# A change to a kernel

A Trainium2 kernel in Tile for eight cores. Each change is traced through the code before it is run; then its result is given, and at the end why.

## The inputs

From the reference program:

~~~python
kernel_name = 'mk_hybrid_d1_jaxref_r4_762c19'
~~~

The reference program's inputs, by name, type and shape, before any split over the cores:

~~~text
L0_attn_a_x: bfloat16 [8, 512, 256]
L0_attn_a_W_in: bfloat16 [256, 1160]
L0_attn_a_W_out: bfloat16 [512, 256]
L0_attn_a_dt_bias: bfloat16 [8]
L0_attn_a_A_log: bfloat16 [8]
L0_attn_a_D_skip: bfloat16 [8]
L0_attn_a_norm_weight: bfloat16 [512]
L0_attn_b_Wq: bfloat16 [256, 256]
L0_attn_b_Wk: bfloat16 [256, 256]
L0_attn_b_Wv: bfloat16 [256, 256]
L0_attn_b_Wb: bfloat16 [256, 8]
L0_attn_b_ln_w: bfloat16 [256]
L0_attn_b_ln_b: bfloat16 [256]
L0_ffn_w1_w: bfloat16 [1024, 256]
L0_ffn_w1_s: bfloat16 [1024]
L0_ffn_w2_w: bfloat16 [1024, 256]
L0_ffn_w2_s: bfloat16 [1024]
L0_ffn_h1_w: bfloat16 [1024, 1024]
L0_ffn_h1_s: bfloat16 [1024]
L0_ffn_h2_w: bfloat16 [1024, 1024]
L0_ffn_h2_s: bfloat16 [1024]
L0_ffn_w3_w: bfloat16 [256, 1024]
L0_ffn_w3_s: bfloat16 [256]
~~~

## The kernel

This version passes the check below.

~~~python
import math
import concourse.bass as bass
from concourse import mybir
BF = mybir.dt.bfloat16
F32 = mybir.dt.float32
ALU = mybir.AluOpType
ACT = mybir.ActivationFunctionType
AX = mybir.AxisListType
CORES = ("core_a", "core_b", "hbm")
GROUPS = [list(range(8))]
def input_shard_spec():
    return {
        "L0_attn_a_x": (CORES, None, None),
        "L0_ffn_w1_w": (CORES, None),
        "L0_ffn_w2_w": (CORES, None),
        "L0_ffn_h1_w": (CORES, None),
        "L0_ffn_h2_w": (CORES, None),
        "L0_ffn_w3_w": (None, CORES),
        "L0_ffn_w1_s": (CORES,),
        "L0_ffn_w2_s": (CORES,),
        "L0_ffn_h1_s": (CORES,),
        "L0_ffn_h2_s": (CORES,),
    }
class K:
    pass
def bc(ap, shape):
    return ap.to_broadcast(shape)
def kernel(tc, ins, outs):
    nc = tc.nc
    with (
        tc.tile_pool(name="const", bufs=1) as cp,
        tc.tile_pool(name="work", bufs=2) as wp,
        tc.tile_pool(name="ps", bufs=1, space=bass.MemoryType.PSUM) as pp,
    ):
        with tc.block(schedule_with_timeline_sim=True):
            _body(tc, nc, ins, outs, cp, wp, pp)
def _body(tc, nc, ins, outs, cp, wp, pp):
    V, S, G, T = nc.vector, nc.scalar, nc.gpsimd, nc.tensor
    I = {k.replace("L0_", ""): v[tuple(slice(None) for _ in v.shape)] for k, v in ins.items()}
    BANKS = {"ffn": 3, "A0": 1, "B0": 1, "A1": 1, "B1": 1, "s": 1}
    def ps(tag, name):
        return pp.tile([128, 512], F32, tag=tag, bufs=BANKS[tag], name=name)
    def tps(tag, name):
        return pp.tile([128, 8, 128], BF, tag=tag, bufs=BANKS[tag], name=name)
    S.preload_act_table_set("natural_log_exp_and_others")
    x_bf = cp.tile([128, 4, 256], BF, name="x_bf")
    xv = I["attn_a_x"].rearrange("b (c p) d -> p (b c) d", p=128)
    for j in range(2):
        nc.sync.dma_start(out=x_bf[:, 2 * j:2 * j + 2], in_=xv[:, 2 * j:2 * j + 2])
    win = cp.tile([128, 2, 1160], BF, name="win")
    winv = I["attn_a_W_in"].rearrange("(k p) n -> p k n", p=128)
    nc.scalar.dma_start(out=win[:, :, 1024:1160], in_=winv[:, :, 1024:1160])
    nc.scalar.dma_start(out=win[:, :, 0:1024], in_=winv[:, :, 0:1024])
    wn = {}
    for nm, cols in (("w1", 256), ("w2", 256), ("h1", 1024), ("h2", 1024)):
        wn[nm] = wp.tile([128, cols], BF, name="n_" + nm, tag="Off") if cols == 1024 else cp.tile([128, cols], BF, name="n_" + nm)
        nc.sync.dma_start(out=wn[nm][:], in_=I["ffn_" + nm + "_w"])
        wn[nm + "s"] = cp.tile([128, 1], BF, name="s_" + nm)
        nc.sync.dma_start(out=wn[nm + "s"][:], in_=I["ffn_" + nm + "_s"].rearrange("(p o) -> p o", o=1))
    wn["w3"] = cp.tile([128, 2, 128], BF, name="n_w3")
    nc.sync.dma_start(out=wn["w3"][:], in_=I["ffn_w3_w"].rearrange("(m p) i -> p m i", p=128))
    wn["w3s"] = cp.tile([128, 2], BF, name="s_w3")
    nc.sync.dma_start(out=wn["w3s"][:], in_=I["ffn_w3_s"].rearrange("(m p) -> p m", p=128))
    alog = cp.tile([128, 8], BF, name="alog")
    nc.scalar.dma_start(out=alog[:], in_=I["attn_a_A_log"].partition_broadcast(128))
    dtb = cp.tile([128, 8], BF, name="dtb")
    nc.scalar.dma_start(out=dtb[:], in_=I["attn_a_dt_bias"].partition_broadcast(128))
    dsk = cp.tile([128, 8], BF, name="dsk")
    nc.sync.dma_start(out=dsk[:], in_=I["attn_a_D_skip"].partition_broadcast(128))
    wout_n = wp.tile([128, 4, 256], BF, name="wout_n", tag="Tb")
    nc.sync.dma_start(out=wout_n[:], in_=I["attn_a_W_out"].rearrange("(k p) n -> p k n", p=128))
    nw = cp.tile([128, 4], BF, name="nw")
    nc.sync.dma_start(out=nw[:], in_=I["attn_a_norm_weight"].rearrange("(k p) -> p k", p=128))
    wqkv = cp.tile([128, 2, 776], BF, name="wqkv")
    for lo, hi, nm in ((0, 256, "Wk"), (256, 264, "Wb"), (264, 520, "Wv"), (520, 776, "Wq")):
        nc.sync.dma_start(out=wqkv[:, :, lo:hi], in_=I["attn_b_" + nm].rearrange("(k p) n -> p k n", p=128))
    lnw = cp.tile([128, 256], BF, name="lnw")
    nc.sync.dma_start(out=lnw[:], in_=I["attn_b_ln_w"].partition_broadcast(128))
    lnb = cp.tile([128, 256], BF, name="lnb")
    nc.sync.dma_start(out=lnb[:], in_=I["attn_b_ln_b"].partition_broadcast(128))
    epsb = cp.tile([128, 1], F32, name="epsb")
    G.memset(epsb[:], 1e-5)
    ident = cp.tile([128, 128], BF, name="ident")
    G.memset(ident[:], 0.0)
    G.affine_select(out=ident[:], in_=ident[:], pattern=[[-1, 128]], compare_op=ALU.not_equal, fill=1.0, base=0, channel_multiplier=1)
    ones32 = cp.tile([128, 128], F32, name="ones32")
    G.memset(ones32[:], 1.0)
    utri = cp.tile([128, 128], F32, name="utri")
    G.affine_select(out=utri[:], in_=ones32[:], pattern=[[1, 128]], compare_op=ALU.is_ge, fill=0.0, base=0, channel_multiplier=-1)
    s3 = cp.tile([96, 32], BF, name="s3")
    G.memset(s3[:], 0.0)
    for m in range(3):
        G.affine_select(out=s3[:], in_=s3[:], pattern=[[-1, 32]], compare_op=ALU.not_equal, fill=1.0, base=-32 * m, channel_multiplier=1)
    freq = cp.tile([128, 16], F32, name="freq")
    for i in range(16):
        V.memset(freq[:, i:i + 1], float(10000.0 ** (-i / 16.0) / (2 * math.pi)))
    hpi = cp.tile([128, 1], F32, name="hpi")
    V.memset(hpi[:], 1.5707960)
    mhalf = cp.tile([128, 16], F32, name="mhalf")
    V.memset(mhalf[:], -0.5)
    maskneg = cp.tile([128, 128], BF, name="maskneg")
    G.memset(maskneg[:], 0.0)
    G.affine_select(out=maskneg[:], in_=maskneg[:], pattern=[[1, 128]], compare_op=ALU.is_ge, fill=-1e30, base=0, channel_multiplier=-1)
    def rstd_of(var_ap, name, stream, scale=1.0):
        t = wp.tile([128, 1], F32, name="ve_" + name, tag="ve_" + stream)
        V.tensor_scalar(out=t[:], in0=var_ap, scalar1=scale, scalar2=1e-5, op0=ALU.mult, op1=ALU.add)
        r = wp.tile([128, 1], F32, name="rs_" + name, tag="rs_" + stream)
        G.tensor_tensor(out=r[:], in0=t[:], in1=mhalf[:, 0:1], op=ALU.pow)
        return r
    def ln_stats(src, name, stream):
        st = wp.tile([128, 6], F32, name="st_" + name, tag="st_" + stream)
        V.bn_stats(out=st[:], in_=src)
        mv = wp.tile([128, 2], F32, name="mv_" + name, tag="mv_" + stream)
        V.bn_aggr(out=mv[:], in_=st[:])
        return mv, rstd_of(mv[:, 1:2], name, stream)
    def norm_T(src, mean, r, name, stream, tag, pool=None):
        xn = wp.tile([128, 256], BF, name="xn_" + name, tag="xn_" + stream)
        V.tensor_scalar(out=xn[:], in0=src, scalar1=mean, scalar2=r, op0=ALU.subtract, op1=ALU.mult)
        p = tps(tag, "trp_" + name)
        for k in range(2):
            T.transpose(p[:, k, :], xn[:, k * 128:(k + 1) * 128], ident[:])
        if pool is not None:
            xT = pool.tile([128, 2, 128], BF, name="xT_" + name)
        else:
            xT = wp.tile([128, 2, 128], BF, name="xT_" + name, tag="xT_" + stream)
        S.copy(out=xT[:], in_=p[:, 0:2, :])
        return xT
    def ln_T(src, name, stream, tag):
        mv, r = ln_stats(src, name, stream)
        return norm_T(src, mv[:, 0:1], r[:], name, stream, tag)
    mva = cp.tile([128, 4, 2], F32, name="mva")
    every = {}
    nblk = {"w1": 2, "w2": 2, "h1": 8, "h2": 8, "w3": 2}
    mine = {n: wp.tile([128, b * 128], BF, name="mine_" + n, tag="NT") if b == 8 else cp.tile([128, b * 128], BF, name="mine_" + n) for n, b in (("w12", 4), ("h1", 8), ("h2", 8), ("w3", 2))}
    for n, b in (("w12", 4), ("h1", 8), ("h2", 8), ("w3", 2)):
        every[n] = cp.tile([128, 8, b * 128], BF, name="ev_" + n)
    sf = {}
    WT = {}
    def scale_w(nm):
        src = wn[nm]
        if nm == "w3":
            for m in range(2):
                V.tensor_scalar_mul(out=src[:, m, :], in0=src[:, m, :], scalar1=sf[nm][:, m:m + 1])
        else:
            V.tensor_scalar_mul(out=src[:], in0=src[:], scalar1=sf[nm][:])
    def tr_w(dst, parts, tag):
        p = tps(tag, "wt_" + dst)
        o = 0
        for nm in parts:
            for j in range(nblk[nm]):
                s_ = wn[nm][:, j, :] if nm == "w3" else wn[nm][:, j * 128:(j + 1) * 128]
                T.transpose(p[:, o, :], s_, ident[:])
                o += 1
        WT[dst] = (p, o)
    def ev_w(dst):
        p, o = WT[dst]
        S.copy(out=mine[dst][:], in_=p[:, 0:o, :].rearrange("p a b -> p (a b)"))
    sz = cp.tile([128, 4, 512], BF, name="sz")
    L = cp.tile([128, 4, 2, 4, 128], BF, name="L")
    for nm in ("w1", "w2", "h1", "h2", "w3"):
        sf[nm] = cp.tile([128, 2 if nm == "w3" else 1], F32, name="sf_" + nm)
        G.tensor_scalar_mul(out=sf[nm][:], in0=wn[nm + "s"][:], scalar1=0.5 if nm == "w2" else 1.0)
    nwf = cp.tile([128, 4], F32, name="nwf")
    G.tensor_copy(out=nwf[:], in_=nw[:])
    wout = cp.tile([128, 4, 256], BF, name="wout")
    dskx = cp.tile([128, 8, 64], BF, name="dskx")
    G.tensor_copy(out=dskx[:], in_=bc(dsk[:].unsqueeze(2), [128, 8, 64]))
    dt = cp.tile([128, 4, 8], F32, name="dt")
    bcs = cp.tile([128, 4, 128], BF, name="bcs")
    rv = cp.tile([128, 4, 2, 2, 16], BF, name="rv")
    rw = cp.tile([128, 4, 2, 2, 16], BF, name="rw")
    cosd = cp.tile([128, 32, 16], BF, name="cosd")
    sind = cp.tile([128, 32, 16], BF, name="sind")
    edec = cp.tile([128, 32], F32, name="edec")
    etot = cp.tile([128, 32], F32, name="etot")
    wdec = cp.tile([128, 32], F32, name="wdec")
    etp = cp.tile([128, 4, 4], F32, name="etp")
    TT = cp.tile([96, 128], BF, name="TT")
    TN = cp.tile([96, 128], BF, name="TN")
    xT = []
    Sst = cp.tile([128, 4, 64], F32, name="Sst")
    Sbd = cp.tile([128, 4, 128], BF, name="Sbd")
    G.memset(Sbd[:], 0.0)
    res = cp.tile([128, 4, 256], F32, name="res")
    last_exp = [None]
    def decay(c, pars=(0, 1)):
        for par in pars:
            lp = ps("ffn", f"lp{c}{par}")
            for hp in range(4):
                q = c * 8 + hp * 2 + par
                T.matmul(lp[:, hp * 128:(hp + 1) * 128], bc(s3[:, q:q + 1], [96, 128]), TN[:], start=(hp == 0), stop=False)
            s3v = s3[:, c * 8:(c + 1) * 8].rearrange("p (a two) -> p a two", two=2)[:, :, par]
            T.matmul(lp[:], TT[:], bc(s3v.unsqueeze(2), [96, 4, 128]), start=False, stop=False)
            T.matmul(lp[:], ident[:], bc(maskneg[:].unsqueeze(1), [128, 4, 128]), start=False, stop=True)
            last_exp[0] = S.activation(out=L[:, c, par].rearrange("p a t -> p (a t)"), in_=lp[:], func=ACT.Exp)
    xs_d, br_d, bT_d = {}, {}, {}
    def mamba_x(c):
        A = f"A{c % 2}"
        xp = ps(A, f"xs{c}")
        for k in range(2):
            T.matmul(xp[:], xT[c][:, k, :], win[:, k, 512:1024], start=(k == 0), stop=(k == 1))
        xdt = wp.tile([128, 8, 64], BF, name=f"xdt{c}", tag="xdt")
        xpv = xp[:].rearrange("p (h n) -> p h n", h=8)
        V.tensor_tensor(out=xdt[:], in0=xpv, in1=bc(dt[:, c, :].unsqueeze(2), [128, 8, 64]), op=ALU.mult)
        xsk = wp.tile([128, 8, 64], BF, name=f"xsk{c}", tag="xsk")
        V.tensor_tensor(out=xsk[:], in0=xpv, in1=dskx[:], op=ALU.mult)
        xs_d[c] = (xdt, xsk)
    def mamba_rot(c, after_first=None):
        br = wp.tile([128, 2, 8, 64], BF, name=f"br{c}", tag="br")
        cc_ = bc(cosd[:, c * 8:(c + 1) * 8].unsqueeze(2), [128, 8, 2, 16])
        ss_ = bc(sind[:, c * 8:(c + 1) * 8].unsqueeze(2), [128, 8, 2, 16])
        t1 = wp.tile([128, 2, 8, 2, 16], BF, name=f"t1{c}", tag="t1")
        t2 = wp.tile([128, 2, 8, 2, 16], BF, name=f"t2{c}", tag="t2")
        for q in range(2):
            (G if c > 1 else V).tensor_tensor(out=t2[:, q], in0=ss_, in1=bc(rw[:, c, q].unsqueeze(1), [128, 8, 2, 16]), op=ALU.mult)
            G.tensor_copy(out=br[:, q, :, 32:64], in_=bc(bcs[:, c, q * 64 + 32:q * 64 + 64].unsqueeze(1), [128, 8, 32]))
        if after_first is not None:
            after_first()
        for q in range(2):
            V.tensor_tensor(out=t1[:, q], in0=cc_, in1=bc(rv[:, c, q].unsqueeze(1), [128, 8, 2, 16]), op=ALU.mult)
            V.tensor_tensor(out=br[:, q, :, 0:32], in0=t1[:, q].rearrange("p h e i -> p h (e i)"), in1=t2[:, q].rearrange("p h e i -> p h (e i)"), op=ALU.add)
        br_d[c] = br
    def mamba_T(c):
        br = br_d[c]
        tp = tps(f"B{c % 2}", f"btp{c}")
        for j in range(8):
            T.transpose(tp[:, j, :], br[:, j // 4, (j % 4) * 2:(j % 4) * 2 + 2, :].rearrange("p h n -> p (h n)"), ident[:])
        bT = wp.tile([128, 2, 4, 128], BF, name=f"bT{c}", tag="bT")
        bT_d[c] = (bT, tp)
    def mamba_bT(c):
        bT, tp = bT_d[c]
        (V.tensor_copy if c == 0 else S.copy)(out=bT[:].rearrange("p q a t -> p (q a) t"), in_=tp[:])
    def mamba_main(c):
        A, B = f"A{c % 2}", f"B{c % 2}"
        xdt, xsk = xs_d[c]
        br, bT = br_d[c], bT_d[c][0]
        M = wp.tile([128, 2, 4, 128], BF, name=f"M{c}", tag="M")
        scp = [ps((A, B)[par], f"sc{c}{par}") for par in range(2)]
        for hp in range(4):
            for par in range(2):
                rows = slice(64 * par, 64 * par + 64)
                T.matmul(scp[par][:, hp * 128:(hp + 1) * 128], bT[rows, 0, hp, :], bT[rows, 1, hp, :], start=True, stop=True)
        for par in range(2):
            V.tensor_tensor(out=M[:, par].rearrange("p a t -> p (a t)"), in0=scp[par][:], in1=L[:, c, par].rearrange("p a t -> p (a t)"), op=ALU.mult)
        if c > 0:
            cd = wp.tile([128, 8, 64], BF, name=f"cd{c}", tag="cd")
            G.tensor_tensor(out=cd[:], in0=br[:, 1], in1=bc(edec[:, c * 8:(c + 1) * 8].unsqueeze(2), [128, 8, 64]), op=ALU.mult)
            tp2 = tps("s", f"cdp{c}")
            for j in range(4):
                T.transpose(tp2[:, j, :], cd[:, 2 * j:2 * j + 2, :].rearrange("p h n -> p (h n)"), ident[:])
            cdT = wp.tile([128, 4, 128], BF, name=f"cdT{c}", tag="cdT")
            S.copy(out=cdT[:], in_=tp2[:, 0:4, :])
        yp = ps(A, f"y{c}")
        T.matmul(yp[:], ident[:], xsk[:].rearrange("p h n -> p (h n)"), start=True, stop=False)
        if c > 0:
            for hp in range(4):
                T.matmul(yp[:, hp * 128:(hp + 1) * 128], cdT[:, hp, :], Sbd[:, hp, :], start=False, stop=False)
        for h in range(8):
            T.matmul(yp[:, h * 64:(h + 1) * 64], M[:, h % 2, h // 2, :], xdt[:, h, :], start=False, stop=(h == 7))
        if c == 0:
            for k in range(4):
                V.tensor_scalar_mul(out=wout[:, k, :], in0=wout_n[:, k, :], scalar1=nwf[:, k:k + 1])
        def state_up():
            xw = wp.tile([128, 8, 64], BF, name=f"xw{c}", tag="xw")
            G.tensor_tensor(out=xw[:], in0=xdt[:], in1=bc(wdec[:, c * 8:(c + 1) * 8].unsqueeze(2), [128, 8, 64]), op=ALU.mult)
            sp_ = ps("s", f"st{c}")
            for hp in range(4):
                T.matmul(sp_[:, hp * 128:(hp + 1) * 128], br[:, 0, 2 * hp:2 * hp + 2, :].rearrange("p h n -> p (h n)"),
                         xw[:, 2 * hp:2 * hp + 2, :].rearrange("p h n -> p (h n)"), start=True, stop=True)
            spv = sp_[:].rearrange("p (a n) -> p a n", a=4)
            if c > 0:
                V.tensor_tensor(out=Sst[:], in0=Sst[:], in1=bc(etp[:, c, :].unsqueeze(2), [128, 4, 64]), op=ALU.mult)
                V.tensor_add(out=Sst[0:64], in0=spv[0:64, :, 0:64], in1=Sst[0:64])
                V.tensor_add(out=Sst[64:128], in0=spv[64:128, :, 64:128], in1=Sst[64:128])
            else:
                V.tensor_copy(out=Sst[0:64], in_=spv[0:64, :, 0:64])
                V.tensor_copy(out=Sst[64:128], in_=spv[64:128, :, 64:128])
            G.tensor_copy(out=Sbd[0:64, :, 0:64], in_=Sst[0:64])
            G.tensor_copy(out=Sbd[64:128, :, 64:128], in_=Sst[64:128])
        if 0 < c < 3:
            state_up()
        g = wp.tile([128, 512], BF, name=f"g{c}", tag="g")
        V.tensor_tensor(out=g[:], in0=yp[:], in1=sz[:, c, :], op=ALU.mult)
        if c == 0:
            state_up()
        g2 = wp.tile([128, 512], BF, name=f"g2{c}", tag="ot")
        ssq = wp.tile([128, 1], F32, name=f"ssq{c}", tag="ssq")
        S.activation(out=g2[:], in_=g[:], func=ACT.Square, accum_out=ssq[:])
        rr = rstd_of(ssq[:], f"rms{c}", "m", scale=1.0 / 512)
        tp3 = tps(B, f"gtp{c}")
        for k in range(4):
            T.transpose(tp3[:, k, :], g[:, k * 128:(k + 1) * 128], ident[:])
        gT = wp.tile([128, 4, 128], BF, name=f"gT{c}", tag="gT")
        S.copy(out=gT[:], in_=tp3[:, 0:4, :])
        op = ps(A, f"op{c}")
        for k in range(4):
            T.matmul(op[:, 0:256], gT[:, k, :], wout[:, k, :], start=(k == 0), stop=(k == 3))
        V.scalar_tensor_tensor(out=res[:, c, :], in0=op[:, 0:256], scalar=rr[:], in1=x_bf[:, c, :], op0=ALU.mult, op1=ALU.add)
    def mamba(c):
        mamba_x(c)
        mamba_rot(c)
        mamba_T(c)
        mamba_bT(c)
        mamba_main(c)
    ET = mybir.EngineType
    with tc.manual_schedule(engines={ET.Activation, ET.PE, ET.DVE}):
        for c in range(4):
            st = wp.tile([128, 6], F32, name=f"st_a{c}", tag="st_a")
            V.bn_stats(out=st[:], in_=x_bf[:, c, :])
            V.bn_aggr(out=mva[:, c, :], in_=st[:])
        lnv = cp.tile([128, 4], F32, name="lnv")
        ra = cp.tile([128, 4], F32, name="ra")
        S.activation(out=lnv[:], in_=mva[:, :, 1], func=ACT.Ln, bias=epsb[:])
        S.activation(out=ra[:], in_=lnv[:], func=ACT.Exp, scale=-0.5)
        xT += [norm_T(x_bf[:, c, :], mva[:, c, 0:1], ra[:, c:c + 1], f"a{c}", "a", "ffn", pool=cp) for c in range(4)]
        av = cp.tile([128, 8], F32, name="av")
        S.activation(out=av[:], in_=alog[:], func=ACT.Exp)
        scale_w("w1")
        scale_w("w2")
        dtu = cp.tile([128, 4, 8], F32, name="dtu")
        bcp = []
        for c in range(4):
            p = ps(("A0", "B0", "A1", "B1")[c], f"bcp{c}")
            bcp.append(p)
            for k in range(2):
                T.matmul(p[:, 0:136], xT[c][:, k, :], win[:, k, 1024:1160], start=(k == 0), stop=(k == 1))
            V.tensor_tensor(out=dtu[:, c, :], in0=p[:, 128:136], in1=dtb[:], op=ALU.add)
        sp = cp.tile([128, 32], F32, name="sp")
        dtu_f = dtu[:].rearrange("p c h -> p (c h)")
        dt_f = dt[:].rearrange("p c h -> p (c h)")
        V.scalar_tensor_tensor(out=sp[:], in0=dtu_f, scalar=-1.0, in1=dtu_f, op0=ALU.mult, op1=ALU.min)
        S.activation(out=sp[:], in_=sp[:], func=ACT.Exp)
        S.activation(out=sp[:], in_=sp[:], func=ACT.Ln, bias=1.0)
        tr_w("w12", ("w1", "w2"), "s")
        zp = {}
        def zmm(c):
            zp[c] = ps("ffn", f"zp{c}")
            for k in range(2):
                T.matmul(zp[c][:], xT[c][:, k, :], win[:, k, 0:512], start=(k == 0), stop=(k == 1))
        scale_w("h1")
        V.scalar_tensor_tensor(out=dt_f, in0=dtu_f, scalar=0.0, in1=sp[:], op0=ALU.max, op1=ALU.add)
        adt = cp.tile([128, 4, 8], F32, name="adt")
        V.tensor_tensor(out=adt[:], in0=dt[:], in1=bc(av[:].unsqueeze(1), [128, 4, 8]), op=ALU.mult)
        dpre = cp.tile([128, 4, 8], F32, name="dpre")
        V.memset(dpre[:, 0, :], 0.0)
        for c in range(1, 4):
            V.tensor_add(out=dpre[:, c, :], in0=dpre[:, c - 1, :], in1=dt[:, c - 1, :])
        mamba_x(0)
        scale_w("h2")
        adt_f = adt[:].rearrange("p c h -> p (c h)")
        ev_w("w12")
        for c in range(4):
            S.copy(out=bcs[:, c, :], in_=bcp[c][:, 0:128])
        cum = ps("s", "cum")
        T.matmul(cum[:, 0:32], utri[:], adt_f, start=True, stop=True)
        T.matmul(cum[:, 64:96], ones32[:], adt_f, start=True, stop=True)
        T.matmul(cum[:, 32:64], utri[:], dt_f, start=True, stop=False)
        T.matmul(cum[:, 32:64], ones32[:], dpre[:].rearrange("p c h -> p (c h)"), start=False, stop=True)
        cums = cp.tile([128, 96], F32, name="cums")
        V.tensor_copy(out=cums[:], in_=cum[:, 0:96])
        tl, th, tt = cums[:, 0:32], cums[:, 32:64], cums[:, 64:96]
        MAGIC = 12582912.0
        ang = wp.tile([128, 32, 16], F32, name="ang", tag="PT")
        rnd = wp.tile([128, 32, 16], F32, name="rnd", tag="PT")
        fs = wp.tile([128, 32, 16], F32, name="fs", tag="A16")
        fc = wp.tile([128, 32, 16], F32, name="fc", tag="A16")
        def rot_s(lo, hi):
            n = hi - lo
            V.tensor_tensor(out=ang[:, lo:hi], in0=bc(th[:, lo:hi].unsqueeze(2), [128, n, 16]), in1=bc(freq[:].unsqueeze(1), [128, n, 16]), op=ALU.mult)
            V.tensor_scalar(out=rnd[:, lo:hi], in0=ang[:, lo:hi], scalar1=MAGIC, scalar2=None, op0=ALU.add)
            V.scalar_tensor_tensor(out=fs[:, lo:hi], in0=rnd[:, lo:hi], scalar=-MAGIC, in1=ang[:, lo:hi], op0=ALU.add, op1=ALU.subtract)
        def rot_c(lo, hi):
            V.tensor_scalar(out=rnd[:, lo:hi], in0=ang[:, lo:hi], scalar1=0.25, scalar2=MAGIC, op0=ALU.add, op1=ALU.add)
            V.scalar_tensor_tensor(out=fc[:, lo:hi], in0=rnd[:, lo:hi], scalar=-MAGIC, in1=ang[:, lo:hi], op0=ALU.add, op1=ALU.subtract)
        def sincos(lo, hi):
            S.activation(out=sind[:, lo:hi], in_=fs[:, lo:hi], func=ACT.Sin, scale=-6.283185)
            S.activation(out=cosd[:, lo:hi], in_=fc[:, lo:hi], func=ACT.Sin, scale=-6.283185, bias=hpi[:])
        wdec_i = cp.tile([128, 32], F32, name="wdec_i")
        S.activation(out=edec[:], in_=tl, func=ACT.Exp, scale=-1.0)
        S.activation(out=etot[:], in_=tt, func=ACT.Exp, scale=-1.0)
        V.tensor_tensor(out=wdec_i[:], in0=tl, in1=tt, op=ALU.subtract)
        S.activation(out=wdec[:], in_=wdec_i[:], func=ACT.Exp)
        tr_w("h1", ("h1",), "A1")
        S.preload_act_table_set("silu_and_others")
        rot_s(0, 8)
        rot_c(0, 8)
        sincos(0, 8)
        zmm(0)
        S.activation(out=sz[:, 0, :], in_=zp[0][:], func=ACT.Silu)
        tsp = cp.tile([128, 96], BF, name="tsp")
        tr1 = cp.tile([128, 32], F32, name="tr1")
        V.tensor_copy(out=tsp[:, 0:32], in_=tl)
        V.tensor_tensor(out=tr1[:], in0=tl, in1=tsp[:, 0:32], op=ALU.subtract)
        V.tensor_copy(out=tsp[:, 32:64], in_=tr1[:])
        V.tensor_tensor(out=tsp[:, 64:96], in0=tr1[:], in1=tsp[:, 32:64], op=ALU.subtract)
        tpp = tps("s", "tpp")
        T.transpose(tpp[:96, 0, :], tsp[:], ident[:])
        ev_w("h1")
        tr_w("h2", ("h2",), "B1")
        ev_w("h2")
        def tn():
            V.tensor_copy(out=TT[:], in_=tpp[:96, 0, :])
            V.tensor_scalar_mul(out=TN[:], in0=tpp[:96, 0, :], scalar1=-1.0)
        bcv = bcs[:].rearrange("p c (q n) -> p (c q) n", q=2)[:, :, 0:32].rearrange("p cq (i e) -> p cq i e", e=2)
        rvf = rv[:].rearrange("p c q e i -> p (c q) e i")
        rwf = rw[:].rearrange("p c q e i -> p (c q) e i")
        G.tensor_copy(out=rvf[:, :, 0, :], in_=bcv[:, :, :, 0])
        G.tensor_copy(out=rvf[:, :, 1, :], in_=bcv[:, :, :, 1])
        G.tensor_copy(out=rwf[:, :, 0, :], in_=bcv[:, :, :, 1])
        G.tensor_scalar_mul(out=rwf[:, :, 1, :], in0=bcv[:, :, :, 0], scalar1=-1.0)
        mamba_rot(0, tn)
        S.preload_act_table_set("natural_log_exp_and_others")
        decay(0, (0,))
        mamba_T(0)
        decay(0, (1,))
        rot_s(8, 32)
        scale_w("w3")
        mamba_bT(0)
        tr_w("w3", ("w3",), "A1")
        ev_w("w3")
        mamba_main(0)
    rot_c(8, 32)
    with tc.issue_after(last_exp[0].ins if hasattr(last_exp[0], "ins") else last_exp[0]), tc.manual_schedule(engines={ET.Activation}):
        S.preload_act_table_set("silu_and_others")
        sincos(8, 32)
        for c in range(1, 4):
            zmm(c)
            S.activation(out=sz[:, c, :], in_=zp[c][:], func=ACT.Silu)
        S.preload_act_table_set("exp_and_others")
        for c in range(1, 4):
            decay(c)
        S.preload_act_table_set("gelu_and_others")
    etv = etot[:].rearrange("p (c a two) -> p c a two", c=4, two=2)
    G.tensor_copy(out=etp[0:64], in_=etv[0:64, :, :, 0])
    G.tensor_copy(out=etp[64:128], in_=etv[64:128, :, :, 1])
    onesb = cp.tile([128, 128], BF, name="onesb")
    G.memset(onesb[:], 1.0)
    negb = cp.tile([128, 128], BF, name="negb")
    G.memset(negb[:], -1.0)
    with tc.collective(replica_groups=GROUPS, shared_outs=[every[n][:] for n in ("w12", "h1", "h2", "w3")], sems=4) as cc:
        for i, n in enumerate(("w12", "h1", "h2", "w3")):
            cc.remote_dma_broadcast_einops(every[n][:], mine[n][:], remote_sem=cc.sems[i], repeat="R p f -> S p R f")
        for i, n in enumerate(("w12", "h1", "h2", "w3")):
            cc.wait_inc(cc.sems[i], 16, acquire=[every[n][:]])
    mP = cp.tile([128, 128], BF, name="mP")
    G.affine_select(out=mP[:], in_=onesb[:], pattern=[[1, 128]], compare_op=ALU.is_ge, fill=0.0, base=0, channel_multiplier=-1)
    G.affine_select(out=mP[:], in_=mP[:], pattern=[[-64, 2], [0, 64]], compare_op=ALU.is_ge, fill=0.0, base=0, channel_multiplier=1)
    blk = cp.tile([128, 128], BF, name="blk")
    G.affine_select(out=blk[:], in_=onesb[:], pattern=[[-16, 8], [0, 16]], compare_op=ALU.is_ge, fill=0.0, base=0, channel_multiplier=1)
    G.affine_select(out=blk[:], in_=blk[:], pattern=[[16, 8], [0, 16]], compare_op=ALU.is_ge, fill=0.0, base=15, channel_multiplier=-1)
    nblk16 = cp.tile([128, 128], BF, name="nblk16")
    G.tensor_scalar_mul(out=nblk16[:], in0=blk[:], scalar1=-1.0)
    mA16 = cp.tile([128, 128], BF, name="mA16")
    G.affine_select(out=mA16[:], in_=nblk16[:], pattern=[[-1, 128]], compare_op=ALU.is_gt, fill=0.0, base=0, channel_multiplier=1)
    mU16 = cp.tile([128, 128], BF, name="mU16")
    G.affine_select(out=mU16[:], in_=nblk16[:], pattern=[[1, 128]], compare_op=ALU.is_gt, fill=0.0, base=0, channel_multiplier=-1)
    mOff = cp.tile([128, 128], BF, name="mOff")
    G.affine_select(out=mOff[:], in_=negb[:], pattern=[[-16, 8], [0, 16]], compare_op=ALU.is_ge, fill=0.0, base=-16, channel_multiplier=1)
    G.affine_select(out=mOff[:], in_=mOff[:], pattern=[[64, 2], [0, 64]], compare_op=ALU.is_ge, fill=0.0, base=63, channel_multiplier=-1)
    bd32 = cp.tile([128, 128], BF, name="bd32")
    G.affine_select(out=bd32[:], in_=onesb[:], pattern=[[-32, 4], [0, 32]], compare_op=ALU.is_ge, fill=0.0, base=0, channel_multiplier=1)
    G.affine_select(out=bd32[:], in_=bd32[:], pattern=[[32, 4], [0, 32]], compare_op=ALU.is_ge, fill=0.0, base=31, channel_multiplier=-1)
    i16 = cp.tile([128, 16], F32, name="i16")
    V.tensor_reduce(out=i16[:], in_=ident[:].rearrange("p (b j) -> p j b", b=8), axis=AX.X, op=ALU.add)
    i16b = cp.tile([128, 8, 16], BF, name="i16b")
    V.tensor_copy(out=i16b[:], in_=bc(i16[:].unsqueeze(1), [128, 8, 16]))
    dexp = cp.tile([128, 8], F32, name="dexp")
    G.memset(dexp[:], 0.5)
    zDS = cp.tile([128, 2, 128], BF, name="zDS")
    G.memset(zDS[:], 0.0)
    e12, eh1, eh2, ew3 = (every[n] for n in ("w12", "h1", "h2", "w3"))
    def hi():
        return tc.high_priority()
    def ffn(c, it, dst, tags=("ffn",), split=1):
        turn = [0]
        def fps(name):
            turn[0] += 1
            return ps(tags[turn[0] % len(tags)], name)
        with hi():
            nT = ln_T(res[:, c, :], f"f{it}{c}", "f", "ffn")
        h1T = wp.tile([128, 8, 128], BF, name=f"h1T{it}{c}", tag="h1T", bufs=3)
        for mg in range(2):
            pa, pb = fps(f"fa{it}{c}{mg}"), fps(f"fb{it}{c}{mg}")
            for w, p in ((0, pa), (1, pb)):
                for m in range(4):
                    for k in range(2):
                        T.matmul(p[:, m * 128:(m + 1) * 128], e12[:, mg * 4 + m, (w * 2 + k) * 128:(w * 2 + k + 1) * 128], nT[:, k, :], start=(k == 0), stop=(k == 1))
            th_ = wp.tile([128, 512], BF, name=f"th{it}{c}{mg}", tag="th")
            u = wp.tile([128, 512], BF, name=f"u{it}{c}{mg}", tag="u")
            with hi():
                S.activation(out=th_[:], in_=pa[:], func=ACT.Tanh, scale=0.5)
                V.scalar_tensor_tensor(out=u[:], in0=th_[:], scalar=1.0, in1=pa[:], op0=ALU.add, op1=ALU.mult)
                V.tensor_tensor(out=h1T[:, mg * 4:mg * 4 + 4, :].rearrange("p m t -> p (m t)"), in0=u[:], in1=pb[:], op=ALU.mult)
        cur = h1T
        for li, ew in enumerate((eh1, eh2)):
            nxt = wp.tile([128, 8, 128], BF, name=f"h{li}{it}{c}", tag=f"hT{li}")
            p = [fps(f"fc{li}{it}{c}{mg}") for mg in range(2)]
            for kh in range(2):
                for mg in range(2):
                    for m in range(4):
                        for k in range(kh * 4, kh * 4 + 4):
                            T.matmul(p[mg][:, m * 128:(m + 1) * 128], ew[:, mg * 4 + m, k * 128:(k + 1) * 128], cur[:, k, :],
                                     start=(m == 0 and k == 0), stop=(m == 3 and k == 7))
            for mg in range(2):
                with hi():
                    S.activation(out=nxt[:, mg * 4:mg * 4 + 4, :].rearrange("p m t -> p (m t)"), in_=p[mg][:], func=ACT.Gelu)
            cur = nxt
        n = 256 // split
        for j in range(split):
            p = fps(f"fd{it}{c}{j}")
            for k in range(8):
                T.matmul(p[:, 0:n], cur[:, k, :], ew3[:, k, j * n:(j + 1) * n], start=(k == 0), stop=(k == 7))
            with hi():
                V.tensor_add(out=dst[j] if split > 1 else dst, in0=p[:, 0:n], in1=res[:, c, j * n:(j + 1) * n])
    DS = cp.tile([128, 2, 128], F32, name="DS")
    state = [None]
    def delta(c):
        A, B = f"A{c % 2}", f"B{c % 2}"
        xT2 = ln_T(res[:, c, :], f"d{c}", "d", A)
        kb = ps(A, f"kb{c}")
        for k in range(2):
            T.matmul(kb[:, 0:264], xT2[:, k, :], wqkv[:, k, 0:264], start=(k == 0), stop=(k == 1))
        qv = ps(B, f"qv{c}")
        for k in range(2):
            T.matmul(qv[:, 256:512], xT2[:, k, :], wqkv[:, k, 264:520], start=(k == 0), stop=(k == 1))
        for g in range(2):
            for k in range(2):
                T.matmul(qv[:, g * 128:(g + 1) * 128], wqkv[:, k, 520 + g * 128:520 + (g + 1) * 128], xT2[:, k, :], start=(k == 0), stop=(k == 1))
        k2 = wp.tile([128, 256], F32, name=f"k2{c}", tag="k2")
        S.activation(out=k2[:], in_=kb[:, 0:256], func=ACT.Square)
        tb = wp.tile([128, 8], F32, name=f"tb{c}", tag="tb")
        S.activation(out=tb[:], in_=kb[:, 256:264], func=ACT.Tanh, scale=0.5)
        sc = wp.tile([128, 16], F32, name=f"sc_{c}", tag="sc_")
        ksq = wp.tile([128, 8], F32, name=f"ksq{c}", tag="ksq")
        V.tensor_reduce(out=ksq[:], in_=k2[:].rearrange("p (h d) -> p h d", h=8), axis=AX.X, op=ALU.add)
        V.tensor_scalar(out=ksq[:], in0=ksq[:], scalar1=1e-24, scalar2=None, op0=ALU.max)
        V.reciprocal(out=ksq[:], in_=ksq[:])
        V.tensor_scalar(out=sc[:, 8:16], in0=tb[:], scalar1=0.125, scalar2=0.125, op0=ALU.mult, op1=ALU.add)
        V.scalar_tensor_tensor(out=sc[:, 0:8], in0=sc[:, 8:16], scalar=4.0, in1=ksq[:], op0=ALU.mult, op1=ALU.mult)
        ex = wp.tile([128, 16], F32, name=f"ex{c}", tag="ex")
        G.tensor_tensor(out=ex[:, 0:8], in0=sc[:, 0:8], in1=dexp[:], op=ALU.pow)
        G.tensor_tensor(out=ex[:, 8:16], in0=sc[:, 8:16], in1=dexp[:], op=ALU.pow)
        rhs = wp.tile([128, 2, 8, 32], BF, name=f"rhs{c}", tag="rhs")
        V.tensor_tensor(out=rhs[:, 1], in0=kb[:, 0:256].rearrange("p (h d) -> p h d", h=8), in1=bc(ex[:, 0:8].unsqueeze(2), [128, 8, 32]), op=ALU.mult)
        kq = wp.tile([128, 2, 2, 128], BF, name=f"kq{c}", tag="kq")
        S.copy(out=kq[:, :, 1, :], in_=qv[:, 0:256].rearrange("p (g t) -> p g t", g=2))
        tv = wp.tile([128, 256], BF, name=f"tv{c}", tag="tv")
        S.activation(out=tv[:], in_=qv[:, 256:512], func=ACT.Tanh, scale=0.5)
        vv = wp.tile([128, 256], BF, name=f"vv{c}", tag="vv")
        V.scalar_tensor_tensor(out=vv[:], in0=tv[:], scalar=1.0, in1=qv[:, 256:512], op0=ALU.add, op1=ALU.mult)
        khat = lambda rows, g: rhs[rows, 1, g * 4:g * 4 + 4, :].rearrange("p h d -> p (h d)")
        allp = slice(0, 128)
        tp = tps(A, f"khp{c}")
        for g in range(2):
            T.transpose(tp[:, g, :], khat(allp, g), ident[:])
        S.copy(out=kq[:, :, 0, :], in_=tp[:, 0:2, :])
        G.tensor_tensor(out=rhs[:, 0], in0=vv[:].rearrange("p (h d) -> p h d", h=8), in1=bc(ex[:, 8:16].unsqueeze(2), [128, 8, 32]), op=ALU.mult)
        PT = wp.tile([128, 8, 128], BF, name=f"PT{c}", tag="PT")
        A16 = wp.tile([128, 8, 128], BF, name=f"A16{c}", tag="A16")
        U16 = wp.tile([128, 8, 128], BF, name=f"U16{c}", tag="bT")
        Off = wp.tile([128, 8, 128], BF, name=f"Off{c}", tag="Off")
        hv = lambda t, r: t[:].rearrange("p (g r) t -> p g r t", g=2)[:, :, r, :]
        mk = lambda m: bc(m[:].unsqueeze(1), [128, 2, 128])
        for r0 in (0, 2):
            gps = {r0: ps(A, f"g{c}{r0}"), r0 + 1: ps(B, f"g{c}{r0 + 1}")}
            for g in range(2):
                for r in (r0, r0 + 1):
                    rows = slice(32 * r, 32 * r + 32)
                    T.matmul(gps[r][:, g * 256:(g + 1) * 256], kq[rows, g, 0, :], kq[rows, g].rearrange("p w t -> p (w t)"), start=True, stop=True,
                             tile_position=(32 * r, 0))
            for r in (r0, r0 + 1):
                gv = gps[r][:].rearrange("p (g w t) -> p g w t", g=2, w=2)
                gs = wp.tile([128, 2, 128], BF, name=f"gs{c}{r}", tag="gs", bufs=4)
                S.copy(out=gs[:], in_=gv[:, :, 0, :])
                V.tensor_tensor(out=hv(A16, r), in0=gs[:], in1=mk(mA16), op=ALU.mult)
                V.tensor_tensor(out=hv(U16, r), in0=gs[:], in1=mk(mU16), op=ALU.mult)
                V.tensor_tensor(out=hv(PT, r), in0=gv[:, :, 1, :], in1=mk(mP), op=ALU.mult)
                G.tensor_tensor(out=hv(Off, r), in0=gs[:], in1=mk(mOff), op=ALU.mult)
        def jac(lhsT, R, base, name, tag):
            p = ps(tag, f"jac{c}_{name}")
            for h in range(8):
                T.matmul(p[:, h * 16:(h + 1) * 16], lhsT[:, h, :], R[:, h, :], start=True, stop=True)
            Rn = wp.tile([128, 8, 16], BF, name=f"R{c}_{name}", tag=f"jR{c % 2}", bufs=4)
            V.tensor_tensor(out=Rn[:].rearrange("p h j -> p (h j)"), in0=p[:, 0:128], in1=base[:].rearrange("p h j -> p (h j)"), op=ALU.add)
            return Rn
        A2 = wp.tile([128, 8, 128], BF, name=f"A2{c}", tag="M")
        for hh in range(2):
            ap_ = ps((A, B)[hh], f"ap{c}{hh}")
            for h in range(4):
                T.matmul(ap_[:, h * 128:(h + 1) * 128], U16[:, hh * 4 + h, :], A16[:, hh * 4 + h, :], start=True, stop=True)
            S.copy(out=A2[:, hh * 4:hh * 4 + 4, :].rearrange("p h t -> p (h t)"), in_=ap_[:])
        Rb = jac(A16, i16b, i16b, "b", A)
        R = Rb
        for it in range(7):
            R = jac(A2, R, Rb, it, B)
        Tb = wp.tile([128, 8, 8, 16], BF, name=f"Tb{c}", tag="Tb")
        blkv = blk[:].rearrange("p (b j) -> p b j", b=8)
        for h in range(8):
            eng = V if h % 2 else G
            eng.tensor_tensor(out=Tb[:, h], in0=bc(R[:, h, :].unsqueeze(1), [128, 8, 16]), in1=blkv, op=ALU.mult)
        Tv = lambda h: Tb[:, h].rearrange("p b j -> p (b j)")
        NT = wp.tile([128, 8, 128], BF, name=f"NT{c}", tag="NT")
        for hh in range(2):
            np_ = ps((A, B)[hh], f"np{c}{hh}")
            for h in range(4):
                T.matmul(np_[:, h * 128:(h + 1) * 128], Off[:, hh * 4 + h, :], Tv(hh * 4 + h), start=True, stop=True)
            S.copy(out=NT[:, hh * 4:hh * 4 + 4, :].rearrange("p h t -> p (h t)"), in_=np_[:])
        hview = lambda p: p.rearrange("p (w h d) -> p w h d", w=2, h=4)
        r0p = ps(A, f"r0p{c}")
        for h in range(8):
            T.matmul(hview(r0p[:, (h // 4) * 256:(h // 4) * 256 + 256])[:, :, h % 4, :], Tv(h), rhs[:, :, h, :], start=True, stop=True)
        R0 = wp.tile([128, 512], BF, name=f"R0{c}", tag="R0")
        S.copy(out=R0[:], in_=r0p[:])
        U = [hview(R0[:, 0:256]), hview(R0[:, 256:512])]
        for it in range(3):
            for hh in range(2):
                p = ps((A, B)[hh], f"hor{c}_{it}{hh}")
                for h in range(4):
                    T.matmul(hview(p[:, 0:256])[:, :, h, :], NT[:, hh * 4 + h, :], U[hh][:, :, h, :], start=True, stop=True)
                Un = wp.tile([128, 256], BF, name=f"U{c}_{it}{hh}", tag=f"U{hh}{c % 2}", bufs=3)
                V.tensor_tensor(out=Un[:], in0=p[:, 0:256], in1=R0[:, hh * 256:hh * 256 + 256], op=ALU.add)
                U[hh] = hview(Un[:])
        tp4 = tps("s", f"wtp{c}")
        for g in range(2):
            T.transpose(tp4[:, g, :], U[g][:, 1].rearrange("p h d -> p (h d)"), ident[:])
        wT = wp.tile([128, 2, 128], BF, name=f"wT{c}", tag="wT")
        S.copy(out=wT[:], in_=tp4[:, 0:2, :])
        Uh = wp.tile([128, 8, 32], BF, name=f"Uh{c}", tag="Uh")
        DSin = []
        for s in range(2):
            P = slice(64 * s, 64 * s + 64)
            prev = state[0]
            DSin.append(prev if prev is not None else zDS)
            if prev is not None:
                up = ps("s", f"up{c}{s}")
                for g in range(2):
                    T.matmul(up[:, g * 128:(g + 1) * 128], wT[:, g, :], prev[:, g, :], start=True, stop=True)
                for hh in range(2):
                    V.tensor_tensor(out=Uh[P, hh * 4:hh * 4 + 4], in0=U[hh][P, 0], in1=up[P, hh * 128:(hh + 1) * 128].rearrange("p (h d) -> p h d", h=4), op=ALU.subtract)
            else:
                for hh in range(2):
                    G.tensor_copy(out=Uh[P, hh * 4:hh * 4 + 4], in_=U[hh][P, 0])
            if c < 3 or s == 0:
                du = ps("s", f"du{c}{s}")
                for g in range(2):
                    T.matmul(du[:, g * 128:(g + 1) * 128], khat(P, g), Uh[P, g * 4:g * 4 + 4, :].rearrange("p h d -> p (h d)"), start=True, stop=True)
                duv = du[:, 0:256].rearrange("p (g v) -> p g v", g=2)
                if prev is None:
                    V.tensor_copy(out=DS[:], in_=duv)
                else:
                    V.tensor_add(out=DS[:], in0=duv, in1=DS[:])
                DSb = wp.tile([128, 2, 128], BF, name=f"DSb{c}{s}", tag="DSb", bufs=4)
                V.tensor_tensor(out=DSb[:], in0=DS[:], in1=bc(bd32[:].unsqueeze(1), [128, 2, 128]), op=ALU.mult)
                state[0] = DSb
        op = ps("s", f"do{c}")
        for s in range(2):
            P = slice(64 * s, 64 * s + 64)
            for g in range(2):
                T.matmul(op[P, g * 128:(g + 1) * 128], kq[:, g, 1, P], DSin[s][:, g, :], start=(g == 0), stop=False)
        for h in range(8):
            T.matmul(op[:, h * 32:(h + 1) * 32], PT[:, h, :], Uh[:, h, :], start=False, stop=(h == 7))
        mv, r = ln_stats(op[:, 0:256], f"o{c}", "o")
        t = wp.tile([128, 256], F32, name=f"ot{c}", tag="ot")
        V.tensor_scalar(out=t[:], in0=op[:, 0:256], scalar1=mv[:, 0:1], scalar2=r[:], op0=ALU.subtract, op1=ALU.mult)
        V.tensor_tensor(out=t[:], in0=t[:], in1=lnw[:], op=ALU.mult)
        G.tensor_tensor(out=res[:, c, :], in0=res[:, c, :], in1=lnb[:], op=ALU.add)
        V.tensor_tensor(out=res[:, c, :], in0=res[:, c, :], in1=t[:], op=ALU.add)
    outv = outs[0].rearrange("b (c p) d -> c p b d", p=128)
    def final(c):
        nsp = 2 if c == 3 else 1
        n = 256 // nsp
        fin = [wp.tile([128, n], BF, name=f"fin{c}{j}", tag=f"fin{n}{j}") for j in range(nsp)]
        ev = [wp.tile([128, 8, n], BF, name=f"evo{c}{j}", tag=f"evo{n}{j}", bufs=2 if nsp == 1 else 1) for j in range(nsp)]
        if nsp == 1:
            ffn(c, 1, fin[0][:])
        else:
            ffn(c, 1, [f[:] for f in fin], tags=("ffn", "A0", "ffn", "B0", "ffn", "A1", "B1"), split=nsp)
        with tc.collective(replica_groups=GROUPS, shared_outs=[e[:] for e in ev], sems=nsp) as cc:
            for j in range(nsp):
                cc.remote_dma_broadcast_einops(ev[j][:], fin[j][:], remote_sem=cc.sems[j], repeat="R p f -> S p R f")
            for j in range(nsp):
                cc.wait_inc(cc.sems[j], 16, acquire=[ev[j][:]])
        for j in range(nsp):
            nc.sync.dma_start(out=outv[c][:, :, j * n:(j + 1) * n], in_=ev[j][:])
    for c in range(1, 4):
        mamba(c)
    for c in range(4):
        ffn(c, 0, res[:, c, :])
        delta(c)
    for c in range(4):
        final(c)
~~~

## The check

Each version is built for the chip and then run in the instruction-level simulator with its race detector on. The run must end, and the outputs must be finite and agree with the reference within bounds. A version can fail by a data race, a semaphore race, a deadlock, NaN or inf, wrong values, a read of memory that it has not written, or a refusal by the build. The simulator fills memory that was never written with NaN and refuses most reads of bytes that still belong to an earlier tile. Tile gives a tile its slot at its first write; tiles of one tag take their slots in the order in which the code first writes them, while other ready work may be reordered; a deadlock over slots is found when the kernel is built.

## Change 1, to the kernel above

~~~diff
--- before.py
+++ after.py
@@ -42,6 +42,8 @@
         return pp.tile([128, 512], F32, tag=tag, bufs=BANKS[tag], name=name)
     def tps(tag, name):
         return pp.tile([128, 8, 128], BF, tag=tag, bufs=BANKS[tag], name=name)
+    wsrc = wp.tile([128, 2, 128], BF, name="wsrc", tag="gs", bufs=4)
+    V.memset(wsrc[:], 0.0)
     S.preload_act_table_set("natural_log_exp_and_others")
     x_bf = cp.tile([128, 4, 256], BF, name="x_bf")
     xv = I["attn_a_x"].rearrange("b (c p) d -> p (b c) d", p=128)
@@ -163,6 +165,7 @@
     nwf = cp.tile([128, 4], F32, name="nwf")
     G.tensor_copy(out=nwf[:], in_=nw[:])
     wout = cp.tile([128, 4, 256], BF, name="wout")
+    G.tensor_tensor(out=wout[:], in0=wout_n[:], in1=bc(nwf[:].unsqueeze(2), [128, 4, 256]), op=ALU.mult)
     dskx = cp.tile([128, 8, 64], BF, name="dskx")
     G.tensor_copy(out=dskx[:], in_=bc(dsk[:].unsqueeze(2), [128, 8, 64]))
     dt = cp.tile([128, 4, 8], F32, name="dt")
@@ -257,9 +260,6 @@
                 T.matmul(yp[:, hp * 128:(hp + 1) * 128], cdT[:, hp, :], Sbd[:, hp, :], start=False, stop=False)
         for h in range(8):
             T.matmul(yp[:, h * 64:(h + 1) * 64], M[:, h % 2, h // 2, :], xdt[:, h, :], start=False, stop=(h == 7))
-        if c == 0:
-            for k in range(4):
-                V.tensor_scalar_mul(out=wout[:, k, :], in0=wout_n[:, k, :], scalar1=nwf[:, k:k + 1])
         def state_up():
             xw = wp.tile([128, 8, 64], BF, name=f"xw{c}", tag="xw")
             G.tensor_tensor(out=xw[:], in0=xdt[:], in1=bc(wdec[:, c * 8:(c + 1) * 8].unsqueeze(2), [128, 8, 64]), op=ALU.mult)
@@ -302,8 +302,15 @@
         mamba_T(c)
         mamba_bT(c)
         mamba_main(c)
+    nwarm = [0]
+    def warm(n):
+        p = ps("s", f"warm{nwarm[0]}")
+        nwarm[0] += 1
+        for i in range(n):
+            T.matmul(p[:], wsrc[:, 0, :], bc(wsrc[:, 1:2, :], [128, 4, 128]), start=True, stop=True)
     ET = mybir.EngineType
     with tc.manual_schedule(engines={ET.Activation, ET.PE, ET.DVE}):
+        warm(12)
         for c in range(4):
             st = wp.tile([128, 6], F32, name=f"st_a{c}", tag="st_a")
             V.bn_stats(out=st[:], in_=x_bf[:, c, :])
@@ -315,8 +322,6 @@
         xT += [norm_T(x_bf[:, c, :], mva[:, c, 0:1], ra[:, c:c + 1], f"a{c}", "a", "ffn", pool=cp) for c in range(4)]
         av = cp.tile([128, 8], F32, name="av")
         S.activation(out=av[:], in_=alog[:], func=ACT.Exp)
-        scale_w("w1")
-        scale_w("w2")
         dtu = cp.tile([128, 4, 8], F32, name="dtu")
         bcp = []
         for c in range(4):
@@ -325,6 +330,8 @@
             for k in range(2):
                 T.matmul(p[:, 0:136], xT[c][:, k, :], win[:, k, 1024:1160], start=(k == 0), stop=(k == 1))
             V.tensor_tensor(out=dtu[:, c, :], in0=p[:, 128:136], in1=dtb[:], op=ALU.add)
+        scale_w("w1")
+        scale_w("w2")
         sp = cp.tile([128, 32], F32, name="sp")
         dtu_f = dtu[:].rearrange("p c h -> p (c h)")
         dt_f = dt[:].rearrange("p c h -> p (c h)")
@@ -345,8 +352,6 @@
         V.memset(dpre[:, 0, :], 0.0)
         for c in range(1, 4):
             V.tensor_add(out=dpre[:, c, :], in0=dpre[:, c - 1, :], in1=dt[:, c - 1, :])
-        mamba_x(0)
-        scale_w("h2")
         adt_f = adt[:].rearrange("p c h -> p (c h)")
         ev_w("w12")
         for c in range(4):
@@ -357,6 +362,7 @@
         T.matmul(cum[:, 32:64], utri[:], dt_f, start=True, stop=False)
         T.matmul(cum[:, 32:64], ones32[:], dpre[:].rearrange("p c h -> p (c h)"), start=False, stop=True)
         cums = cp.tile([128, 96], F32, name="cums")
+        scale_w("h2")
         V.tensor_copy(out=cums[:], in_=cum[:, 0:96])
         tl, th, tt = cums[:, 0:32], cums[:, 32:64], cums[:, 64:96]
         MAGIC = 12582912.0
@@ -372,35 +378,45 @@
         def rot_c(lo, hi):
             V.tensor_scalar(out=rnd[:, lo:hi], in0=ang[:, lo:hi], scalar1=0.25, scalar2=MAGIC, op0=ALU.add, op1=ALU.add)
             V.scalar_tensor_tensor(out=fc[:, lo:hi], in0=rnd[:, lo:hi], scalar=-MAGIC, in1=ang[:, lo:hi], op0=ALU.add, op1=ALU.subtract)
+        def rot_rest():
+            n = 24
+            thr = bc(th[:, 8:32].unsqueeze(2), [128, n, 16])
+            fr = bc(freq[:].unsqueeze(1), [128, n, 16])
+            G.tensor_tensor(out=ang[:, 8:32], in0=thr, in1=fr, op=ALU.mult)
+        def rot_rest2():
+            V.tensor_scalar(out=rnd[:, 8:32], in0=ang[:, 8:32], scalar1=MAGIC, scalar2=None, op0=ALU.add)
+            V.scalar_tensor_tensor(out=fs[:, 8:32], in0=rnd[:, 8:32], scalar=-MAGIC, in1=ang[:, 8:32], op0=ALU.add, op1=ALU.subtract)
+            rot_c(8, 32)
         def sincos(lo, hi):
             S.activation(out=sind[:, lo:hi], in_=fs[:, lo:hi], func=ACT.Sin, scale=-6.283185)
             S.activation(out=cosd[:, lo:hi], in_=fc[:, lo:hi], func=ACT.Sin, scale=-6.283185, bias=hpi[:])
         wdec_i = cp.tile([128, 32], F32, name="wdec_i")
-        S.activation(out=edec[:], in_=tl, func=ACT.Exp, scale=-1.0)
-        S.activation(out=etot[:], in_=tt, func=ACT.Exp, scale=-1.0)
-        V.tensor_tensor(out=wdec_i[:], in0=tl, in1=tt, op=ALU.subtract)
-        S.activation(out=wdec[:], in_=wdec_i[:], func=ACT.Exp)
         tr_w("h1", ("h1",), "A1")
         S.preload_act_table_set("silu_and_others")
+        ev_w("h1")
         rot_s(0, 8)
         rot_c(0, 8)
+        rot_rest()
         sincos(0, 8)
-        zmm(0)
-        S.activation(out=sz[:, 0, :], in_=zp[0][:], func=ACT.Silu)
         tsp = cp.tile([128, 96], BF, name="tsp")
         tr1 = cp.tile([128, 32], F32, name="tr1")
         V.tensor_copy(out=tsp[:, 0:32], in_=tl)
         V.tensor_tensor(out=tr1[:], in0=tl, in1=tsp[:, 0:32], op=ALU.subtract)
         V.tensor_copy(out=tsp[:, 32:64], in_=tr1[:])
         V.tensor_tensor(out=tsp[:, 64:96], in0=tr1[:], in1=tsp[:, 32:64], op=ALU.subtract)
+        zmm(0)
+        S.activation(out=sz[:, 0, :], in_=zp[0][:], func=ACT.Silu)
+        tr_w("h2", ("h2",), "B1")
+        ev_w("h2")
         tpp = tps("s", "tpp")
         T.transpose(tpp[:96, 0, :], tsp[:], ident[:])
-        ev_w("h1")
-        tr_w("h2", ("h2",), "B1")
-        ev_w("h2")
         def tn():
             V.tensor_copy(out=TT[:], in_=tpp[:96, 0, :])
             V.tensor_scalar_mul(out=TN[:], in0=tpp[:96, 0, :], scalar1=-1.0)
+        for c in range(1, 4):
+            zmm(c)
+            S.activation(out=sz[:, c, :], in_=zp[c][:], func=ACT.Silu)
+        sincos(8, 32)
         bcv = bcs[:].rearrange("p c (q n) -> p (c q) n", q=2)[:, :, 0:32].rearrange("p cq (i e) -> p cq i e", e=2)
         rvf = rv[:].rearrange("p c q e i -> p (c q) e i")
         rwf = rw[:].rearrange("p c q e i -> p (c q) e i")
@@ -409,24 +425,22 @@
         G.tensor_copy(out=rwf[:, :, 0, :], in_=bcv[:, :, :, 1])
         G.tensor_scalar_mul(out=rwf[:, :, 1, :], in0=bcv[:, :, :, 0], scalar1=-1.0)
         mamba_rot(0, tn)
-        S.preload_act_table_set("natural_log_exp_and_others")
+        rot_rest2()
+        S.preload_act_table_set("exp_and_others")
         decay(0, (0,))
+        V.tensor_tensor(out=wdec_i[:], in0=tl, in1=tt, op=ALU.subtract)
         mamba_T(0)
+        mamba_x(0)
         decay(0, (1,))
-        rot_s(8, 32)
+        S.activation(out=wdec[:], in_=wdec_i[:], func=ACT.Exp)
+        S.activation(out=edec[:], in_=tl, func=ACT.Exp, scale=-1.0)
+        S.activation(out=etot[:], in_=tt, func=ACT.Exp, scale=-1.0)
         scale_w("w3")
         mamba_bT(0)
         tr_w("w3", ("w3",), "A1")
         ev_w("w3")
         mamba_main(0)
-    rot_c(8, 32)
     with tc.issue_after(last_exp[0].ins if hasattr(last_exp[0], "ins") else last_exp[0]), tc.manual_schedule(engines={ET.Activation}):
-        S.preload_act_table_set("silu_and_others")
-        sincos(8, 32)
-        for c in range(1, 4):
-            zmm(c)
-            S.activation(out=sz[:, c, :], in_=zp[c][:], func=ACT.Silu)
-        S.preload_act_table_set("exp_and_others")
         for c in range(1, 4):
             decay(c)
         S.preload_act_table_set("gelu_and_others")
~~~

### Trace

1. The hunks in order.
- `wsrc`: a new bf16 [128, 2, 128] tile in tag "gs" (4 slots), zeroed on Vector.
- `wout`: one GpSimd product replaces four Vector products in `mamba_main(0)`.
- `warm(12)`: 12 matmuls into one PSUM tile of tag "s" (one bank).
- `scale_w("w1")` and `scale_w("w2")` move behind the `dtu` adds.
- `mamba_x(0)` and `scale_w("h2")` leave their old places; `scale_w("h2")` now precedes the `cums` copy.
- `rot_rest` (GpSimd) and `rot_rest2` (Vector) replace `rot_s(8, 32)` and the outer `rot_c(8, 32)`.
- The three decay exponentials move down.
- `ev_w("h1")` moves up, `zmm(0)` moves down, and h2 is transposed ahead of `tpp`.
- `zmm(1..3)`, their Silu calls and `sincos(8, 32)` come ahead of `mamba_rot(0, tn)`.
- `rot_rest2()` follows `mamba_rot(0, tn)`, then comes the "exp_and_others" preload; `mamba_x(0)` follows `mamba_T(0)`.
- The block after the manual section loses its silu and exp preloads, `sincos` and `zmm`.

2. `wsrc`: who writes it before `warm` reads it? `V.memset(wsrc[:], 0.0)` covers all 256 columns per partition. The matmul takes `wsrc[:, 0, :]` as [128, 128] and the broadcast of `wsrc[:, 1:2, :]` as 4×128 = 512 moving columns. The output is 512 fp32 = 2 KiB, one bank, which the Trainium skill's PSUM page gives as the limit for one matmul. Each of the 12 uses `start=True`, so nothing accumulates. The later "gs" tiles of `delta` have the same shape, so the slot size does not change.

3. Tag "s" has one slot. First writes in code order are: warm0, w12, cum, tpp, then st0 in `mamba_main(0)`. Does each predecessor finish without needing a later one?
- warm0 has only Tensor accesses.
- w12 is read by `ev_w("w12")`, ahead of cum.
- cum is read by the `cums` copy, ahead of tpp.
- tpp is read by `tn()` inside `mamba_rot(0, tn)`, ahead of st0.

The order holds, with no cycle.

4. `wout` on GpSimd: `wout_n`, `nwf` and the output are all SBUF, so the PSUM ban does not apply. `nwf[:].unsqueeze(2)` broadcasts [128, 4, 1] to [128, 4, 256], the same per-k column as the removed loop. `nwf` is written one line earlier in the trace by `G.tensor_copy`, and Tile adds the waits. Its readers, the `op` matmuls, come later.

5. `scale_w` moves: w1 and w2 are scaled before `tr_w("w12", ...)`; h2 is scaled before `tr_w("h2", ...)`; h1 is unchanged. Each transpose still reads scaled weights.

6. `mamba_x(0)` now comes after `mamba_T(0)`. It writes tag "A0" after bcp0, whose readers, the `dtu` add and the `bcs` copy, are earlier. Its own readers `xdt` and `xsk` are Vector work traced before `mamba_main(0)` writes `sc00` into "A0". `dt` and `dskx` exist. This closes.

7. Tag "ffn", three slots: trp_a0..3, zp0, zp1, zp2, zp3, then lp00, lp01. Each trp is read by its `S.copy`. zp3 needs the oldest of its predecessors released; trp_a0..3 are long done and zp0 is read by the Silu straight after `zmm(0)`. On the Activation queue Silu 0 stands before Silu 3, so zp3 can get its slot. lp00 follows Silu 1. There is no cycle in the printed order.

8. A1 and B1: bcp2 and bcp3 are drained by the `bcs` copies; h1 on A1 is drained by `ev_w("h1")`, h2 on B1 by `ev_w("h2")`, and w3 then takes A1. Moving `ev_w("h1")` up only brings the drain nearer.

9. The rotation for chunks 1 to 3: do the angle remainders exist when Sin reads them? The reader is `S.activation(out=sind[:, lo:hi], in_=fs[:, lo:hi], func=ACT.Sin, ...)` with lo=8, hi=32, and the same with `fc`. Writers of `fs` traced before it:
- `rot_s(0, 8)` writes `fs[:, 0:8]`;
- `rot_rest()` writes only `ang[:, 8:32]`;
- `rot_c(0, 8)` writes `fc[:, 0:8]`.

The only writers of `fs[:, 8:32]` and `fc[:, 8:32]` are in `rot_rest2()` (and the `rot_c(8, 32)` it calls). That call stands after `mamba_rot(0, tn)`, while `sincos(8, 32)` stands before `bcv = ...`, ahead of it.

10. Could the call order be repaired by scheduling? Tile derives dependencies from the traced order, so a read traced before a write makes the write wait for the read (a write-after-read). `rot_rest2` on Vector therefore waits for `sincos(8, 32)`. Activation and Vector are also in the `manual_schedule` set. Every schedule that keeps these edges runs Sin first.

11. What bytes does that Sin meet? `fs` and `fc` are the first two tiles of tag "A16" (2 slots); the `A16` tiles of `delta` come much later. So no earlier tile of that tag has filled columns 8:32, which are 24×16 = 384 fp32 per partition in each tile. The slots were taken by the first writes to 0:8, and the remaining 384 elements are untouched. The simulator has NaN there. The read of `fs[:, 8:32]` is the first access to them.

12. If the run went on, `sind` and `cosd` at 8:32 would hold NaN, and `mamba_rot(1..3)` multiplies them into `br`, then the scores, the state and `res`. No later `sincos` rewrites them, since the one in the outer block is removed. The results of `rot_rest2` are read by nothing.

13. The other moves. `wdec_i` is written before its Exp, and `wdec` is produced before `state_up` in `mamba_main(0)`; `edec` and `etot` are needed only from c=1 and by `etp`. The Exp calls stand after the "exp_and_others" preload; by the Trainium skill's ScalarE page that set holds exp. `last_exp[0]` is set by `decay(0, (1,))`. No fault here.

14. Weighing: one fault is certain on every schedule, `sincos(8, 32)` traced ahead of the only code that fills its inputs. It is a read of never-written SBUF; the NaN it would spread (E) is its consequence and the nearest alternative label. No deadlock or illegal operand was found that would stop the build earlier. The forecast is a failure at the first Sin over `fs[:, 8:32]`, as an uninitialised read.

Verdict before the run: it reads memory that it has not written, or goes out of bounds (chance of passing: 3 in 100).

### Result

The version read memory that it had not written, or went out of bounds.

~~~text
concourse.bass_interp.WorkerFailure: Worker process crashed during simulation: 1 (exit code 1), 2 (exit code 1), 3 (exit code 1), 4 (exit code 1), 5 (exit code 1), 6 (exit code 1), 7 (exit code 1), 8 (exit code 1)
Worker 1 raised RuntimeError: Attempt to read data for sbuf tensor fs_356 (id: 92) accessed memory that's uninitialized
(The other workers' errors are in this exception's `raised`, and on stderr.)
~~~

## Trying a fix

Step 9 found it: Worker 1's uninitialized `fs_356` (id 92) is the `fs` whose columns 8:32 `sincos(8, 32)` reads. A repair must trace `rot_rest2()` ahead of that call; directly before it keeps the GpSimd product and early Sin.

~~~diff
--- before.py
+++ after.py
@@ -417,4 +417,5 @@
             zmm(c)
             S.activation(out=sz[:, c, :], in_=zp[c][:], func=ACT.Silu)
+        rot_rest2()
         sincos(8, 32)
         bcv = bcs[:].rearrange("p c (q n) -> p (c q) n", q=2)[:, :, 0:32].rearrange("p cq (i e) -> p cq i e", e=2)
@@ -426,5 +427,4 @@
         G.tensor_scalar_mul(out=rwf[:, :, 1, :], in0=bcv[:, :, :, 0], scalar1=-1.0)
         mamba_rot(0, tn)
-        rot_rest2()
         S.preload_act_table_set("exp_and_others")
         decay(0, (0,))
~~~

Both remainders are now written for 8:32 before Sin reads them, and `rot_rest()` has already supplied `ang[:, 8:32]`. Vector waits there only for that GpSimd product, which needs `cums` and `freq`, so no cycle appears. No tile or byte is added. The remaining risk is a second fault hidden behind the first, in the warm-up matmuls or the reordered PSUM users; the printed slot orders show none. Chance of passing: 88 in 100.

The patched version passed the check.

The pass confirms that the rest of change 1 stands in the simulator once the remainders precede Sin; the patched version was not run on a chip. The patch cures the fault. It gives up running `rot_rest2()` behind `mamba_rot(0, tn)`: in Vector's manual order chunk 0's rotation and `tn()` now stand behind it and its wait for the GpSimd product. By the printed order, `sincos(8, 32)` could instead move to just after the old `rot_rest2()` call; that version was not run.

## Why change 1 failed

The rule comes from the code and Tile's tracking of accesses in traced order: a read traced before a write gets no dependency on it; the later write waits for the read. In the original kernel `rot_s(8, 32)` and `rot_c(8, 32)` were both traced before `sincos(8, 32)`, which protected these reads.

A chip would be harmed too (not run): Sin would take leftover SBUF bytes, and no later call rewrites `cosd` and `sind` at 8:32, which `mamba_rot` uses for chunks 1 to 3.

The trace in hindsight. The verdict before the run was right. Steps 9 to 11 hold and decided it: the list of writers, the traced order that turns the late write into a write-after-read, and the unwritten elements.

Step 7's "lp00 follows Silu 1" also holds: with three slots lp00 takes the slot of zp1, which Silu 1 releases.

The first result settles the doubt about a slot deadlock or build refusal ahead of the read, since the program was built and ran as far as the Sin. The NaN spread of step 12 was not reached. The patched version's pass shows that no second fault that the check can see was hidden behind this one.

To carry over. When a producer is split or moved later, or its consumer is moved earlier, in a Tile kernel, check for each column range that the stage writing the consumer's operand is traced before the call, since a later write only waits for the read.
